# A change to a kernel

A Trainium2 kernel in raw Bass. Each change is traced through the code before it is run; then its result is given, and at the end why.

## The inputs

From the reference program:

~~~python
kernel_name = 'mk_flamingo_gated_d2_seqx_r4_af06a6'
~~~

The reference program's inputs, by name, type and shape:

~~~text
x: float32 [2, 1024, 256]
ctx_2048: float32 [2, 77, 512]
mask_BxS2_if0: int32 [2, 77]
g_xattn: float32 [2]
g_ffn: float32 [2]
L0_xattn_W_in: float32 [256, 256]
L0_xattn_b_in: float32 [256]
L0_xattn_g_res: float32 [256]
L0_xattn_g_init: float32 [512]
L0_ffn_Wr: float32 [256, 8]
L0_ffn_br: float32 [8]
L0_ffn_W1: float32 [8, 256, 1024]
L0_ffn_b1: float32 [8, 1024]
L0_ffn_W2: float32 [8, 1024, 256]
L0_ffn_b2: float32 [8, 256]
L1_xattn_w_qkv: float32 [768, 256]
L1_xattn_w_proj: float32 [256, 256]
L1_xattn_b_proj: float32 [256]
L1_ffn_gate_w: float32 [32, 256]
L1_ffn_w1: float32 [32, 256, 192]
L1_ffn_w3: float32 [32, 256, 192]
L1_ffn_w2: float32 [32, 192, 256]
L1_ffn_e_bias: float32 [32]
~~~

## The kernel

This version passes the check below. Parts that the changes do not touch are left out, as marked.

~~~python
from contextlib import ExitStack, contextmanager
import numpy as np
import concourse.bass as bass
from concourse import mybir
F32 = mybir.dt.float32
BF16 = mybir.dt.bfloat16
F16 = mybir.dt.float16
U32 = mybir.dt.uint32
I32 = mybir.dt.int32
ALU = mybir.AluOpType
ACT = mybir.ActivationFunctionType
AX = mybir.AxisListType
P = 128
B, S, D = 2, 1024, 256
DK = D // P
NTOK = B * S
NTILE = NTOK // P
# ... lines 18 to 24 left out
NT1 = (NTOK * K1 - E1) // P + E1
# ... lines 26 to 64 left out
    def __init__(self, eng, sem, carrier=None):
        self.eng, self.sem, self.base, self.k, self.it, self.per, self.carrier = eng, sem, 0, 0, None, 0, carrier
# ... lines 67 to 98 left out
def make_env(nc, ctx, a, out):
# ... lines 100 to 107 left out
    e.sem = new_semaphore
# ... lines 109 to 129 left out
    e.token_u = sb("token_u", [P, NT1 + RING1], U32)
    e.row_u = sb("row_u", [P, NT0], U32)
    e.slot_u = sb("slot_u", [P, NTILE, K1], U32)
    e.gate = sb("gate", [P, NTILE, K1])
# ... lines 134 to 140 left out
    e.ps = ctx.enter_context(nc.psum_tensor("ps", [P, 8, HB], F32))
# ... lines 142 to 144 left out
    e.y = [dram("y0", [NTOK * K0 + P, D]), dram("y1", [NT1 * P, D])]
# ... lines 146 to 169 left out
    e.raw.gate = carve(RAW0 + (6 + DK) * D * 4, [D])
# ... lines 171 to 189 left out
def prepare(e):
    nc, a, ps = e.nc, e.a, e.ps
    sem = e.sem
# ... lines 193 to 213 left out
    earlier = buf([CL])[0:CL]
# ... lines 215 to 236 left out
    with nc.Block() as block:
# ... lines 238 to 304 left out
        def _(act):
            def copies(first, end):
                for n in range(first, end):
                    rows, dst, scale = turn[n][1:]
                    act.wait_ge(tr_raw, n + 1)
                    if scale is None:
                        nc.scalar.activation(dst, ps[:, TRB + n % NTR, 0:rows], ACT.Copy).then_inc(tr_done, 1)
                    else:
                        nc.scalar.activation(dst, ps[:, TRB + n % NTR, 0:rows], ACT.Copy, scale=scale).then_inc(tr_done, 1)
# ... lines 314 to 373 left out
def load_small(e, eng):
    a, raw = e.a, e.raw
    for dst, src in (
# ... lines 377 to 380 left out
        (raw.gate[0:E1, :], a["L1_ffn_gate_w"]),
# ... lines 382 to 392 left out
def later_turns(e):
    turn, raw = [], e.raw
    for dk in range(DK):
# ... lines 396 to 399 left out
        turn.append((raw.gate[0:E1, dk * P:(dk + 1) * P], E1, e.gateT[:, dk, :]))
# ... lines 401 to 415 left out
def mix_and_score(e):
    nc, ps, sem = e.nc, e.ps, e.sem
    xn_ready, xT_raw, xT_ready = sem("mix_xn_ready"), sem("mix_xT_raw"), sem("mix_xT_ready")
# ... lines 419 to 435 left out
    with nc.Block() as block:
# ... lines 437 to 481 left out
        def _(pe):
            for s in range(STEPS_ALL):
                i = s
                if i < NTILE:
                    pe.wait_ge(xn_ready, i + 1)
                    if i >= 2:
                        pe.wait_ge(xT_ready, i - 1)
# ... lines 489 to 492 left out
                if 0 <= j < NTILE:
                    pe.wait_ge(xT_ready, j + 1)
# ... lines 495 to 521 left out
        def _(act):
            for s in range(STEPS_ALL):
                i = s
                if i < NTILE:
                    if i >= U:
                        act.wait_ge(xT_raw, i - U + 1)
                    nc.scalar.activation(xn[:, i % U, :], e.x[:, i, :], ACT.Identity, scale=e.rstd[:, i:i + 1], bias=e.shift[:, i:i + 1]).then_inc(xn_ready, 1)
                j = s - 1
                if 0 <= j < NTILE:
# ... lines 531 to 533 left out
                    nc.scalar.activation(xT[:, j % 2, :, :].rearrange("p k t -> p (k t)"), ps[:, XB + j % 2, 0:D], ACT.Copy).then_inc(xT_ready, 1)
# ... lines 535 to 539 left out
                if 0 <= i < NTILE:
# ... lines 541 to 545 left out
                    nc.scalar.activation(zn[:, i % R, :], e.x[:, i, :], ACT.Identity, scale=e.rstd[:, i:i + 1], bias=e.shift[:, i:i + 1]).then_inc(zn_ready, 1)
                j = s - BEHIND - 1
                if 0 <= j < NTILE:
# ... lines 549 to 551 left out
                    nc.scalar.activation(zT[:, j % 2, :, :].rearrange("p k t -> p (k t)"), ps[:, ZB + j % 2, 0:D], ACT.Copy).then_inc(zT_ready, 1)
def route(e, layer):
    nc, ps, sem = e.nc, e.ps, e.sem
    ne, kk, nt = ((E0, K0, NT0), (E1, K1, NT1))[layer]
# ... lines 556 to 572 left out
    N, NQ = NTILE * ne, NTILE * kk
# ... lines 574 to 578 left out
    chosen = buf([kk, NTILE, ne], BF16)
# ... lines 580 to 585 left out
    slot = buf([NTILE, kk]); slot_i = buf([NTILE, kk]).bitcast(I32)
    part_i = buf([NTILE, kk]).bitcast(I32); part = buf([NTILE, kk]); minus_part = buf([NTILE, kk])
    tile_i = part_i; tile_f = e.tile_f = buf([NTILE, kk])
    row1 = buf([NTILE, kk]); minus_row1 = buf([NTILE, kk])
    choice_rows = NTOK if layer == 0 else 0
    spare = buf([1])
    w = buf([NTILE, kk]); tot = buf([NTILE])
# ... lines 593 to 604 left out
    with nc.Block() as block:
        @block.gpsimd
        def _(pool):
            g_ = nc.gpsimd
            g_.iota(row1, pattern=[[P, NTILE], [choice_rows, kk]], base=1, channel_multiplier=1, allow_small_or_imprecise_dtypes=True)
            g_.iota(minus_row1, pattern=[[-P, NTILE], [-choice_rows, kk]], base=-1, channel_multiplier=-1, allow_small_or_imprecise_dtypes=True)
            g_.iota(spare, pattern=[[0, 1]], base=NTOK * kk + 1, channel_multiplier=1, allow_small_or_imprecise_dtypes=True).then_inc(pool_step, 1)
# ... lines 612 to 618 left out
        def _(act):
# ... lines 620 to 622 left out
            else:
                nc.scalar.activation(sig, e.logits, ACT.Exp, scale=-1.0).then_inc(act_out, 1)
            if layer == 0:
                act.wait_ge(tr_raw, 1)
                nc.scalar.activation(e.b1T, ps[:, TRB, 0:E0 * HK0], ACT.Copy)
# ... lines 628 to 631 left out
            for t in range(TURNS):
# ... lines 633 to 637 left out
                for u in range(WA[t % 2]):
# ... lines 639 to 642 left out
                    nc.scalar.activation(row_is[t % 2][:, u, :], off[t % 2][:, u, :], ACT.Relu, bias=rf[:, q:q + 1], scale=mrf[:, q:q + 1]).then_inc(row_ready, 1)
        @block.vector
        def _(dve):
# ... lines 646 to 659 left out
            if layer == 0:
                ch(v.tensor_tensor(w, top[:, :, 0:kk], bc(top[:, :, 0], kk), ALU.subtract))
                v.engine_nop().then_inc(act_in, 1)
            ch(v.tensor_copy(topf, topi))
            picked = [topf[:, :, k] for k in range(kk)]
            if layer == 1:
                v.tensor_tensor(lows, topf[:, :, 0:kk:2], topf[:, :, 1:kk:2], ALU.min)
                ch(v.tensor_tensor(highs, topf[:, :, 0:kk:2], topf[:, :, 1:kk:2], ALU.max))
# ... lines 668 to 674 left out
            for k in range(kk):
                v.tensor_tensor(chosen[:, k], e.iota[:, 0:ne].unsqueeze(1).broadcast_to([P, NTILE, ne]), bc(picked[k], ne), ALU.is_equal)
            ch(v.memset(tot, 0.0))
            for k in range(1, kk - 1):
                ch(v.tensor_tensor(maskb, maskb if k > 1 else chosen[:, 0], chosen[:, k], ALU.add))
            v.tensor_tensor(maskb, maskb if kk > 2 else chosen[:, 0], chosen[:, kk - 1], ALU.add).then_inc(mask_ready, 1)
            if layer == 0:
# ... lines 682 to 684 left out
                ch(v.scalar_tensor_tensor(e.gate[:, :, 0:kk], w, e.tg[:, 2:3], bc(tot, kk), ALU.mult, ALU.mult))
# ... lines 686 to 698 left out
            for k in range(kk):
# ... lines 700 to 787 left out
def experts0_to_router1(e):
    nc, ps, sem = e.nc, e.ps, e.sem
    gathered = [sem(f"e0_gathered{r}") for r in range(RING0)]
    x_turned, xT_ready = sem("e0_x_turned"), sem("e0_xT_ready")
# ... lines 792 to 796 left out
    ZEROS = NT1 * D // (NT0 - 1)
    assert ZEROS * (NT0 - 1) == NT1 * D
# ... lines 799 to 811 left out
    with nc.Block() as block:
# ... lines 813 to 835 left out
        def _(pe):
# ... lines 837 to 844 left out
            def up(j, r, turn):
                pe.wait_ge(w1_in[r % 2], turn * (RING0 // 2 * 16) + (r // 2 + 1) * 16)
                pe.wait_ge(xT_ready, j + 1)
# ... lines 848 to 857 left out
                    if k == 0:
                        pe.wait_ge(low_ready, j * HALF + HALF)
                    if k == HALF:
                        pe.wait_ge(high_ready, j * HALF + HALF)
                    last = nc.tensor.matmul(ps[:, YB + r % 2, 0:D], hT[:, r % 2, k, :], e.w2[:, ex, k, :], start=(k == 0), stop=(k == HK0 - 1))
                last.then_inc(y_raw, 1)
            def body(j, r, turn, first, last):
                up(j, r, turn)
                if not last:
                    turn_x(j + 1, (r + 1) % RING0, turn + (r + 1) // RING0)
                if not first:
                    down(j - 1, (r - 1) % RING0)
            turn_x(0, 0, 0)
            tile_loop(pe, NT0, RING0, body)
            down(NT0 - 1, (NT0 - 1) % RING0)
            project.tensor(pe)
            attention.tensor(pe)
            output.tensor(pe)
        @block.scalar
        def _(act):
            def copy_x(j, r):
                act.wait_ge(x_turned, j + 1)
                nc.scalar.activation(xT[:, r % 2].rearrange("p k t -> p (k t)"), ps[:, XB, 0:D], ACT.Copy).then_inc(xT_ready, 1)
            def body(j, r, turn, first, last):
                if not last:
                    copy_x(j + 1, (r + 1) % RING0)
                ex = act.value_load(e.expert[0:1, bass.ds(j, 1)], min_val=0, max_val=E0 - 1)
                act.wait_ge(h_raw, j * 2 + 1)
                if at_least(j, 2):
                    act.wait_ge(y_raw, j - 1)
                for k in range(HALF):
                    nc.scalar.activation(hT[:, r % 2, k, :], chunk(r, k), ACT.Relu, bias=e.b1T[:, bass.ds(ex * HK0 + k, 1)]).then_inc(low_ready, 1)
            copy_x(0, 0)
            tile_loop(act, NT0, RING0, body)
            project.scalar(act)
            attention.scalar(act)
            output.scalar(act)
        @block.vector
        def _(dve):
            v = nc.vector
            def out(j, r, turn, fresh):
                ex = dve.value_load(e.expert[0:1, bass.ds(j, 1)], min_val=0, max_val=E0 - 1)
                if not fresh:
                    dve.wait_ge(y_stored, j * 16 - (RING0 - 1) * 16)
                v.tensor_copy(e.rcol[:, r:r + 1], e.row_u[:, bass.ds(j, 1)])
                dve.wait_ge(y_raw, j + 1)
                v.tensor_tensor(e.ysb[:, r, :], ps[:, YB + r % 2, 0:D], e.b2bc[:, ex, :], ALU.add).then_inc(y_ready, 1)
            def next_column(j, r):
                if not isinstance(j, int) or j + RING0 < NT0:
                    dve.wait_ge(x_turned, j + 1)
                    token_column(e, dve, j + RING0, r, tcol_ready)
            def body(j, r, turn, first, last):
                ex = dve.value_load(e.expert[0:1, bass.ds(j, 1)], min_val=0, max_val=E0 - 1)
                dve.wait_ge(h_raw, j * 2 + 2)
                if at_least(j, 2):
                    dve.wait_ge(y_raw, j - 1)
                for k in range(HALF, HK0):
                    v.tensor_scalar(hT[:, r % 2, k, :], chunk(r, k), e.b1T[:, bass.ds(ex * HK0 + k, 1)], 0.0, ALU.add, ALU.max).then_inc(high_ready, 1)
                if not last:
                    next_column(j + 1, (r + 1) % RING0)
                if not first:
                    out(j - 1, (r - 1) % RING0, turn if r else turn - 1, isinstance(j, int) and j <= RING0)
            for j in range(RING0):
                token_column(e, dve, j, j, tcol_ready)
            v.memset(zero, 0.0).then_inc(zero_set, 1)
            next_column(0, 0)
            tile_loop(dve, NT0, RING0, body)
            out(NT0 - 1, (NT0 - 1) % RING0, (NT0 - 1) // RING0, False)
            project.vector(dve)
            attention.vector(dve)
            output.vector(dve)
def experts1(e):
    nc, ps, sem = e.nc, e.ps, e.sem
    kk = K1
    gathered = [sem(f"e1_gathered{r}") for r in range(XRING)]
    w13_in = [sem(f"e1_w13_in{r}") for r in range(RING1)]
    x_turned, xT_ready = sem("e1_x_turned"), sem("e1_xT_ready")
    gu_raw, silu_ready, h_ready = sem("e1_gu_raw"), sem("e1_silu_ready"), sem("e1_h_ready")
    y_raw, y_ready, carrier = sem("e1_y_raw"), sem("e1_y_ready"), sem("e1_carrier")
    y_stored = [sem(f"e1_y_stored{r}") for r in range(RING1)]
# ... lines 938 to 943 stand in the diff
    hT = e.carve(o, [2, 2, P], base=e.scr); o += 2 * 2 * P * 4
    assert o <= E1_SCRATCH
    XB, GB, UB, YB = 0, 2, 4, 6
    LAG_Y = RING1 + 2
    NQ = NTILE * kk
    xg = e.carve(XG_AT, [XRING, D])
    scores = e.carve(YG_AT, [kk, NTILE * E1])
    w = e.carve(YG_AT + kk * NTILE * E1 * 4, [NTILE, kk])
    tot = e.carve(YG_AT + kk * NTILE * E1 * 4 + NQ * 4, [NTILE])
    latest = e.carve(YG_AT + kk * NTILE * E1 * 4 + NQ * 4 + NTILE * 4, [1])[0:NQ]
    rows = [e.carve(at, [D]) for at in range(YG_AT, LOGITS1_AT - D * 4 + 1, D * 4)]
    rows += [e.carve(at, [D], base=e.scr) for at in range(E1_SCRATCH, NTILE * D * 4, D * 4)]
    rows += [e.xg[:, r, :] for r in range(RING1)]
    rows += [e.carve(LOGITS1_AT + n * D * 4, [D]) for n in range(2)]
# ... lines 958 to 963 stand in the diff
        @block.gpsimd
        def _(pool):
            for j in range(NT1):
                n = max(j - XRING + 1, -(-(j - XHEAD) * 2 // 3))
                if n > 0:
                    pool.wait_ge(x_turned, n)
                    pool.sem_inc(carrier, 1)
                pool.indirect_dma_start(out=xg[:, j % XRING, :], out_offset=None, in_=e.xn[1],
                                        in_offset=bass.IndirectOffsetOnAxis(ap=e.token_u[:, j:j + 1], axis=0)).then_inc(gathered[j % XRING], 16)
            pool.wait_ge(need_ready, 1)
            pool.sem_inc(carrier, 1)
            for k in range(kk):
                for i in range(NTILE):
                    if k < kk - 1:
                        q = i * kk + k
                        last_tile = pool.value_load(e.need[0:1, q:q + 1], min_val=RING1 + 1, max_val=NT1 + RING1)
                        pool.wait_ge(y_ready, last_tile)
                        pool.sem_inc(carrier, 1)
                    elif i == 0:
                        pool.wait_ge(y_ready, NT1 + RING1)
                        pool.sem_inc(carrier, 1)
                    pool.indirect_dma_start(out=yg(i, k), out_offset=None, in_=e.y[1],
                                            in_offset=bass.IndirectOffsetOnAxis(ap=e.slot_u[:, i, k:k + 1], axis=0)).then_inc(got[k][i // 2], 16)
        @block.sync
        def _(sp):
            def load(j, r):
                ex = sp.value_load(e.expert[0:1, j:j + 1], min_val=0, max_val=E1 - 1)
                if j >= RING1:
                    sp.wait_ge(gu_raw, (j - RING1) * 2 + 2)
                for at, name in ((0, "L1_ffn_w1"), (I1, "L1_ffn_w3")):
                    sp.dma_start(e.w13[:, r, :, at:at + I1], e.a[name][bass.ds(ex, 1)].rearrange("e (k p) i -> p (e k) i", p=P)).then_inc(w13_in[r], 16)
            def store(j, r):
                sp.wait_ge(y_ready, j + 1)
                sp.dma_start(e.y[1][j * P:(j + 1) * P, :], e.ysb[:, r, :]).then_inc(y_stored[r], 16)
            for j in range(NT1):
                load(j, j % RING1)
                if j >= LAG_Y:
                    store(j - LAG_Y, (j - LAG_Y) % RING1)
            for j in range(NT1 - LAG_Y, NT1):
                store(j, j % RING1)
        @block.tensor
        def _(pe):
            def turn_x(j):
                pe.wait_ge(gathered[j % XRING], j // XRING * 16 + 16)
                for k in range(DK):
                    last = nc.tensor.transpose(ps[:, XB + j % 2, k * P:(k + 1) * P], xg[:, j % XRING, k * P:(k + 1) * P], e.ident[:])
                last.then_inc(x_turned, 1)
            def gate_up(j, r):
                pe.wait_ge(w13_in[r], j // RING1 * 32 + 32)
                pe.wait_ge(xT_ready, j + 1)
                for n in range(3):
                    for k in range(DK):
                        ins = nc.tensor.matmul(chunk(j, n), e.w13[:, r, k, n * P:(n + 1) * P], xT[:, j % 2, k, :], start=(k == 0), stop=(k == DK - 1))
                    if n != 1:
                        ins.then_inc(gu_raw, 1)
            def down(j):
                ex = pe.value_load(e.expert[0:1, j:j + 1], min_val=0, max_val=E1 - 1)
                if j >= 2:
                    pe.wait_ge(y_ready, j - 1)
                pe.wait_ge(h_ready, j + 1)
                for k, n in enumerate((IA, IB_PAD)):
                    last = nc.tensor.matmul(ps[:, YB + j % 2, 0:D], hT[0:n, j % 2, k, :], e.w2b[0:n, ex, k, :], start=(k == 0), stop=(k == 1))
                last.then_inc(y_raw, 1)
            nc.tensor.transpose(ps[0:NQ, YB, 0:P], e.tile_f.rearrange("p i k -> p (i k)"), e.ident[:]).then_inc(need_raw, 1)
            for j in range(2):
                turn_x(j)
            for j in range(NT1):
                if j >= 2:
                    pe.wait_ge(h_ready, j - 1)
                gate_up(j, j % RING1)
                if j == 1:
                    pe.wait_ge(need_max, 1)
                    nc.tensor.transpose(ps[0:1, YB + 1, 0:NQ], latest, e.ident[0:NQ, 0:NQ]).then_inc(need_raw, 1)
                if j == 2:
                    pe.wait_ge(e.w2_in, 32 * (E1 // W2_TURN))
                    pe.wait_ge(need_ready, 1)
                if j >= 2:
                    down(j - 2)
                if j < NT1 - 2:
                    turn_x(j + 2)
            for j in (NT1 - 2, NT1 - 1):
                down(j)
        @block.scalar
        def _(act):
            def copy_x(j):
                act.wait_ge(x_turned, j + 1)
                if j >= 2:
                    act.wait_ge(gu_raw, (j - 2) * 2 + 2)
                nc.scalar.activation(xT[:, j % 2].rearrange("p k t -> p (k t)"), ps[:, XB + j % 2, 0:D], ACT.Copy).then_inc(xT_ready, 1)
            for j in range(2):
                copy_x(j)
            for j in range(NT1):
                if j >= 2:
                    act.wait_ge(h_ready, j - 1)
                act.wait_ge(gu_raw, j * 2 + 1)
                nc.scalar.activation(silu[:, j % 2, 0, :], chunk(j, 0), ACT.Silu).then_inc(silu_ready, 1)
                act.wait_ge(gu_raw, j * 2 + 2)
# ... lines 1061 to 1066 stand in the diff
                act.dma_start(o[:, i, :], e.x[:, i, :]).then_inc(stored, 16)
            act.wait_ge(stored, 16 * NTILE)
        @block.vector
        def _(dve):
            v = nc.vector
            ch = Chain(dve, gate_step)
            def out(j):
                r = j % RING1
                if j >= RING1:
                    dve.wait_ge(y_stored[r], j // RING1 * 16)
                if j >= NT1:
                    v.engine_nop().then_inc(y_ready, 1)
                else:
                    dve.wait_ge(y_raw, j + 1)
                    v.tensor_copy(e.ysb[:, r, :], ps[:, YB + j % 2, 0:D]).then_inc(y_ready, 1)
            v.memset(hT[IB:IB_PAD, :, 1, :], 0.0)
            for k in range(kk):
                ins = v.tensor_tensor(scores[:, k].rearrange("p (i e) -> p i e", e=E1), e.chosen[:, k], e.sig, ALU.mult)
            ch(ins)
            for k in range(kk):
                ins = v.tensor_reduce(w[:, :, k], scores[:, k].rearrange("p (i e) -> p i e", e=E1), AX.X, ALU.add)
            ch(ins)
            ch(v.tensor_reduce(tot, w, AX.X, ALU.add))
            ch(v.reciprocal(tot, tot))
            ch(v.scalar_tensor_tensor(e.gate[:], w, e.tg[:, 3:4], tot.unsqueeze(2).broadcast_to([P, NTILE, kk]), ALU.mult, ALU.mult))
            dve.wait_ge(need_raw, 1)
            v.tensor_reduce(latest, ps[0:NQ, YB, 0:P], AX.X, ALU.max).then_inc(need_max, 1)
            for j in range(NT1):
                if j == 2:
                    dve.wait_ge(need_raw, 2)
                    v.tensor_scalar(e.need[:], ps[0:1, YB + 1, 0:NQ], float(RING1 + 1), None, ALU.add).then_inc(need_ready, 1)
                dve.wait_ge(silu_ready, j * 2 + 2)
                if j >= 2:
                    dve.wait_ge(y_raw, j - 1)
                v.tensor_tensor(hT[0:IB, j % 2, 0, :], chunk(j, 1)[IB:P], silu[0:IB, j % 2, 0, :], ALU.mult)
                v.tensor_tensor(hT[IB:P, j % 2, 0, :], chunk(j, 2)[0:IB], silu[IB:P, j % 2, 0, :], ALU.mult)
                v.tensor_tensor(hT[0:IB, j % 2, 1, :], chunk(j, 2)[IB:P], silu[0:IB, j % 2, 1, :], ALU.mult).then_inc(h_ready, 1)
                if j >= 2:
# ... lines 1105 to 1120 stand in the diff
        def buf(shape, dt=F32):
            got = e.carve(at[0], shape, dt)
            at[0] += int(np.prod(shape)) * (2 if dt in (BF16, F16) else 4)
            assert at[0] <= end, (at[0], end)
            return got
        return buf
    k_at = TOP - GH * (KEYS + 1) * 2
    assert k_at >= e.free0
    q_aug0 = place(e.b2_at, e.wqkv_at)([2, GH, HB], BF16)
    k_aug0 = place(k_at, TOP)([GH, KEYS + 1], BF16)
    v_at = ATT0 + B * MT * D * 4
    e.v_all = place(ATT0, v_at)([B, MT, D])
    buf = place(v_at, e.b2_at)
    e.xn_a = buf([4, D]); e.xT_a = buf([2, DK, HB]); e.parts = [buf([4, 3, HB], BF16), e.carve(0, [4, 3, HB], BF16, base=e.scr)]; e.left = buf([4, HB])
    buf = place(v_at, e.b2_at)
    e.q_aug = [q_aug0, buf([2, GH, HB], BF16)]
    e.k_aug = [k_aug0, buf([GH, KEYS + 1], BF16)]
    prob1 = buf([GH, HB])
    e.v_g = [buf([MT, GH, HD + 1]) for _ in range(2)]
    e.oT = buf([HB])
    buf = place(e.wqkv_at, k_at)
    e.prob = [buf([GH, HB]), prob1]
    e.mx = buf([2 * GH, TPB // 2, 3]).rearrange("p (c h) t k -> p c h t k", c=2); e.row_max = buf([GH, TPB // 2]); e.neg_all = buf([P], BF16); e.rest = buf([GH, TPB // 2]); e.negT = buf([P], BF16)
    e.neg = e.neg_all[:, 0:3 * GH * TPB // 2].rearrange("p (n h t) -> p n h t", n=3, h=GH)
    e.rec = buf([TPB // 2, GH])
    e.sums = buf([TPB // 2, GH, HD + 1])
    e.att = e.carve(0, [NTILE, D], base=e.scr)
def combine_and_project(e, y_ready, y_stored):
    nc, ps, sem, a = e.nc, e.ps, e.sem, e.a
    step, var_ready, std_ready, shift_ready = (sem("qkv_" + n) for n in ("step", "var", "std", "shift"))
    xn_ready, xT_raw, xT_ready, v_raw, v_done = (sem("qkv_" + n) for n in ("xn_ready", "xT_raw", "xT_ready", "v_raw", "v_done"))
    unit_raw, part0, left1, part1, unit_done = (sem("qkv_" + n) for n in ("unit_raw", "part0", "left1", "part1", "unit_done"))
    stored = e.qkv_stored = [[sem(f"qkv_stored{n}_{u}") for u in range(4)] for n in range(2)]
    e.loaded = [sem(f"at_loaded{u}") for u in range(2)]
    e.q2_loaded = [sem(f"at_q2_loaded{u}") for u in range(2)]
    e.unit_done = unit_done
    U = 4
    CH = NTOK // HB
    kp = e.kp.rearrange("c (k p) b t -> k p b c t", p=P)
    SCALE = (float(HD) ** -0.5, 1.0)
    XB, VB, UB = 0, 2, 4
    kk = K0
    got = [sem(f"qkv_got{i}") for i in range(NTILE)]
    summed, added = sem("qkv_summed"), sem("qkv_added")
    yg = e.carve(YG0, [NTILE, kk, D])
    wturn = later_turns(e)
    w_raw, w_done = sem("qkv_w_raw"), sem("qkv_w_done")
    NTR = 4
    def gpsimd(pool):
        def third_parts(c, w):
            for n in range(4):
                pool.wait_ge(part1, (c + 1) * 4 + n + 1)
                nc.gpsimd.tensor_tensor(e.parts[c % 2][:, n, 2, 0:w], e.left[:, n, 0:w], e.parts[c % 2][:, n, 1, 0:w], ALU.subtract).then_inc(unit_done, 1)
        third_parts(-1, CL)
        for c in range(CH):
            third_parts(c, HB)
    def sync(sp):
        sp.wait_ge(y_stored, 16 * NT0)
        y = e.y[0][0:NTOK * kk, :].rearrange("(k i p) d -> p i k d", k=kk, p=P)
        for i in range(NTILE):
            sp.dma_start(yg[:, i, :, :], y[:, i, :, :]).then_inc(got[i], 16)
        for n in range(4):
            sp.wait_ge(unit_done, n + 1)
            sp.dma_start(kp[n % DK, :, n // DK, :, 0:CL], e.parts[1][:, n, :, 0:CL]).then_inc(stored[1][n], 16)
        for c in range(CH - 1):
            store_chunk(e, sp, c)
            if (c + 1) * HB == S:
                for n in range(4):
                    sp.wait_ge(stored[0][n], 16 * (c // 2 + 1))
                    sp.wait_ge(stored[1][n], 16 * (1 + (c + 1) // 2))
                load_group(e, sp, 0, 0)
    def tensor(pe):
        for n, (src, rows, dst) in enumerate(wturn):
            if n >= NTR:
                pe.wait_ge(w_done, n - NTR + 1)
            nc.tensor.transpose(ps[:, XB + n % NTR, 0:rows], src, e.ident[0:rows, 0:rows]).then_inc(w_raw, 1)
        pe.wait_ge(w_done, len(wturn))
        pe.wait_ge(y_ready, NT0)
        for n in range(4):
            nc.tensor.transpose(ps[:, UB + n, 0:CL], e.ctx[:, n // DK, (n % DK) * P:(n % DK + 1) * P], e.ident[0:CL, 0:CL]).then_inc(unit_raw, 1)
        def turn(c):
            for u in range(U):
                i = c * U + u
                pe.wait_ge(xn_ready, i + 1)
                if i >= 2:
                    pe.wait_ge(xT_ready, i - 1)
# ... lines 1207 to 1210 left out
        for c in range(CH):
            for u in range(U):
                i = c * U + u
                pe.wait_ge(xT_ready, i + 1)
# ... lines 1215 to 1226 left out
    def scalar(act):
        for n, (src, rows, dst) in enumerate(wturn):
            act.wait_ge(w_raw, n + 1)
            nc.scalar.activation(dst, ps[:, XB + n % NTR, 0:rows], ACT.Copy).then_inc(w_done, 1)
# ... lines 1231 to 1233 left out
        def norm(c):
            act.wait_ge(shift_ready, c + 1)
            for u in range(U):
# ... lines 1237 to 1239 left out
                nc.scalar.activation(e.xn_a[:, u, :], e.x[:, i, :], ACT.Identity, scale=e.rstd[:, i:i + 1], bias=e.shift[:, i:i + 1]).then_inc(xn_ready, 1)
        def copy(c):
            for u in range(U):
                i = c * U + u
                act.wait_ge(xT_raw, i + 1)
                nc.scalar.activation(e.xT_a[:, c % 2, :, u * P:(u + 1) * P], ps[:, XB + i % 2, 0:D].rearrange("p (k t) -> p k t", k=DK), ACT.Copy).then_inc(xT_ready, 1)
        def first_parts(c, w):
            for n in range(4):
# ... lines 1248 to 1251 left out
                nc.scalar.activation(e.parts[c % 2][:, n, 0, 0:w], ps[:, UB + n, 0:w], ACT.Copy, scale=SCALE[n // DK] if c >= 0 else 1.0).then_inc(part0, 1)
        def second_parts(c, w):
            for n in range(4):
                act.wait_ge(left1, (c + 1) * 4 + n + 1)
                nc.scalar.activation(e.parts[c % 2][:, n, 1, 0:w], e.left[:, n, 0:w], ACT.Copy).then_inc(part1, 1)
# ... lines 1257 to 1270 left out
    def vector(dve):
# ... lines 1272 to 1276 left out
        def combined(c, tiles):
            for i in tiles:
                dve.wait_ge(got[i], 16)
                v.scalar_tensor_tensor(e.x[:, i, :], yg[:, i, 0, :], e.gate[:, i, 0:1], e.x[:, i, :], ALU.mult, ALU.add).then_inc(summed, 1)
            for i in tiles:
                dve.wait_ge(summed, i + 1)
                v.scalar_tensor_tensor(e.x[:, i, :], yg[:, i, 1, :], e.gate[:, i, 1:2], e.x[:, i, :], ALU.mult, ALU.add).then_inc(added, 1)
            for i in tiles:
                dve.wait_ge(added, i + 1)
# ... lines 1286 to 1331 left out
def store_chunk(e, sp, c):
    qp = e.qp.rearrange("c (k p) t -> k p c t", p=P)
    kp = e.kp.rearrange("c (k p) b t -> k p b c t", p=P)
    b, t0 = divmod(c * HB, S)
# ... lines 1336 to 1366 left out
def attend(e, project):
    nc, ps, sem = e.nc, e.ps, e.sem
# ... lines 1369 to 1376 left out
    half_out, half_inverted, half_done = (sem("at_half_" + n) for n in ("out", "inverted", "done"))
# ... lines 1378 to 1507 left out
    def tensor(pe):
# ... lines 1509 to 1513 left out
        def maximum(g, u, c, n, pos, before):
            th, k = divmod(n, 2)
            t, h = divmod(th, GH)
# ... lines 1517 to 1548 left out
        def score(g, u, s, h):
            c, mt = divmod(s, MT)
# ... lines 1551 to 1560 left out
        for pos in range(MAXES + BEFORE):
            c, n = divmod(pos, MAXES)
# ... lines 1563 to 1614 left out
    def scalar(act):
        odds = Odds()
        def out(count):
            act.wait_ge(pv_done, count * MT)
            nc.scalar.activation(e.oT, ps[:, AB, :], ACT.Copy).then_inc(half_out, 1)
        def turned(count):
# ... lines 1621 to 1624 left out
            nc.scalar.activation(e.sums, o[:, :, :, 0:HD + 1], ACT.Copy).then_inc(misc_done, 1)
# ... lines 1626 to 1649 left out
    def vector(dve):
# ... lines 1651 to 1654 left out
        def maximum(c, n, pos, before):
            th, k = divmod(n, 2)
            t, h = divmod(th, GH)
# ... lines 1658 to 1707 left out
        for pos in range(MAXES + BEFORE):
            c, n = divmod(pos, MAXES)
# ... lines 1710 to 1724 left out
def project_and_score(e, attention):
    nc, ps, sem = e.nc, e.ps, e.sem
# ... lines 1727 to 1777 left out
    def scalar(act):
        for s in range(STEPS_ALL):
            j = s - 1
            if 0 <= j < NTILE:
# ... lines 1782 to 1784 left out
                nc.scalar.activation(aT[:, j % 2, :, :].rearrange("p k t -> p (k t)"), ps[:, AB + j % 2, 0:D], ACT.Copy).then_inc(aT_ready, 1)
# ... lines 1786 to 1790 left out
            if 0 <= i < NTILE:
                if i % CHUNK == 0:
                    act.wait_ge(shift_ready, i // CHUNK + 1)
                nc.scalar.activation(zn[:, i, :], e.x[:, i, :], ACT.Identity, scale=e.rstd[:, i:i + 1], bias=e.shift[:, i:i + 1]).then_inc(zn_ready, 1)
            j = s - BEHIND - 1
            if 0 <= j < NTILE:
# ... lines 1797 to 1799 left out
                nc.scalar.activation(zT[:, j % 2, :, :].rearrange("p k t -> p (k t)"), ps[:, ZB + j % 2, 0:D], ACT.Copy).then_inc(zT_ready, 1)
# ... lines 1801 to 1852 left out
~~~

## The check

Each version is built for the chip and then run in the instruction-level simulator with its race detector on. The run must end, and the outputs must be finite and agree with the reference within bounds. A version can fail by a data race, a semaphore race, a deadlock, NaN or inf, wrong values, a read of memory that it has not written, or a refusal by the build. The simulator fills memory that was never written with NaN and refuses most reads of bytes that still belong to an earlier tile. The race detector takes semaphore waits and drains, with what follows from them, as order. Queue order serves between TensorE's matmuls and transposes, except in the row-tile case below; on another engine it does not order a compute instruction's write after an earlier compute instruction's read, whatever the distance. It also counts as data races, when nothing orders them, two engines on one PSUM bank and 32-partition quadrant, reads included; two matmuls from different row tiles of one tiling mode into one bank and quadrant; and two Pool instructions in which different Q7 cores both read or both write the same 16 partitions, the cores being counted from each operand's start partition. A wait on an engine's compute instruction covers its earlier compute instructions. Most reads of SBUF or PSUM bytes last written under another tensor's name are refused, padding included.

## Change 1, to the kernel above

~~~diff
--- before.py
+++ after.py
@@ -938,6 +938,7 @@
     need_raw, need_max, need_ready = sem("e1_need_raw"), sem("e1_need_max"), sem("e1_need_ready")
     got = [[sem(f"e1_got{k}_{p}") for p in range(NTILE // 2)] for k in range(kk)]
     gate_step, summed, added, stored = sem("e1_gate_step"), sem("e1_summed"), sem("e1_added"), sem("e1_stored")
+    weighed = sem("e1_weighed")
     o = 0
     xT = e.carve(o, [2, DK, P], base=e.scr); o += 2 * DK * P * 4
     silu = e.carve(o, [2, 2, P], base=e.scr); o += 2 * 2 * P * 4
@@ -958,6 +959,9 @@
     assert len(rows) >= NQ, len(rows)
     def yg(i, k):
         return rows[k * NTILE + i]
+    WB = 6
+    def weighted(n):
+        return ps[:, n // 2 % WB, n % 2 * D:n % 2 * D + D]
     def chunk(j, n):
         return ps[:, GB + j % 2, 0:P] if n == 0 else ps[:, UB + j % 2, (n - 1) * P:n * P]
     with nc.Block() as block:
@@ -1061,6 +1065,16 @@
                 nc.scalar.activation(silu[0:IB, j % 2, 1, :], chunk(j, 1)[0:IB], ACT.Silu).then_inc(silu_ready, 1)
                 if j < NT1 - 2:
                     copy_x(j + 2)
+            act.wait_ge(xT_ready, NT1)
+            act.wait_ge(h_ready, NT1)
+            for k in range(kk - 1):
+                for i in range(NTILE):
+                    n = k * NTILE + i
+                    if i % 2 == 0:
+                        act.wait_ge(got[k][i // 2], 32)
+                    if n >= 2 * WB:
+                        act.wait_ge(summed, n - 2 * WB + 1)
+                    nc.scalar.activation(weighted(n), yg(i, k), ACT.Copy, scale=e.gate[:, i, k:k + 1]).then_inc(weighed, 1)
             o = e.out.rearrange("b (t p) d -> p (b t) d", p=P)
             for i in range(NTILE):
                 act.wait_ge(added, i + 1)
@@ -1105,16 +1119,22 @@
                     out(j - 2)
             for j in range(NT1 - 2, NT1 + RING1):
                 out(j)
-            def add(i, k):
-                done = (k * NTILE + i) - NTILE + 1
+            def add_weighted(i, k):
+                n = k * NTILE + i
                 if k > 0:
-                    dve.wait_ge(summed, done)
-                v.scalar_tensor_tensor(e.x[:, i, :], yg(i, k), e.gate[:, i, k:k + 1], e.x[:, i, :], ALU.mult, ALU.add).then_inc(summed if k < kk - 1 else added, 1)
-            for k in range(kk):
-                for p in range(NTILE // 2):
-                    dve.wait_ge(got[k][p], 32)
-                    add(2 * p, k)
-                    add(2 * p + 1, k)
+                    dve.wait_ge(summed, n - NTILE + 1)
+                dve.wait_ge(weighed, n + 1)
+                v.tensor_tensor(e.x[:, i, :], weighted(n), e.x[:, i, :], ALU.add).then_inc(summed, 1)
+            def add_last(i, k):
+                dve.wait_ge(summed, k * NTILE + i - NTILE + 1)
+                v.scalar_tensor_tensor(e.x[:, i, :], yg(i, k), e.gate[:, i, k:k + 1], e.x[:, i, :], ALU.mult, ALU.add).then_inc(added, 1)
+            for k in range(kk - 1):
+                for i in range(NTILE):
+                    add_weighted(i, k)
+            for p in range(NTILE // 2):
+                dve.wait_ge(got[kk - 1][p], 32)
+                add_last(2 * p, kk - 1)
+                add_last(2 * p + 1, kk - 1)
 def attention_buffers(e):
     def place(start, end):
         at = [start]
~~~

### Trace

1. The hunks in order:
 - Hunk 1 adds a semaphore, `weighed`.
 - Hunk 2 adds `WB = 6` and `weighted(n)`, a view of PSUM bank `n // 2 % WB`, columns `n % 2 * D` to `+ D`.
 - Hunk 3 (scalar) adds two waits, `xT_ready` and `h_ready` at `NT1`. It then adds a loop over `kk - 1` choices and `NTILE` tiles that waits on `got` and `summed`, writes `weighted(n)` from `yg(i, k)` scaled by `e.gate`, and increments `weighed`.
 - Hunk 4 (vector) replaces `add` by `add_weighted` for all but the last choice, and `add_last` for the last. The `got` waits for the early choices leave the vector engine; `summed` and `added` are incremented as before.

2. Shapes and operands. `NTOK = 2048`, `NTILE = 16`, `D = 256`. `ps` is `[P, 8, HB]` in F32. In the projection, four tiles of 128 make one chunk of `HB` (`u * P:(u + 1) * P`, `U = 4`), so `HB` is 512 and a bank is 2 KiB.
 - `weighted(0)` is bank 0 columns 0 to 255, and `weighted(1)` is bank 0 columns 256 to 511.
 - `weighted(2)` starts bank 1, `weighted(11)` ends bank 5, and `weighted(12)` is bank 0 columns 0 to 255 again.
 - The scalar engine writes fp32 to PSUM with a `[P, 1]` scale, which is legal. The vector add has one PSUM input and one SBUF input, and the Trainium skill's PSUM page allows at most one from PSUM. Nothing is out of bounds.

3. Do the new writes meet leftovers of the expert loop in banks 0 to 5?
 - Banks 0 and 1 (`XB`) hold the turned x. They are written by TensorE and read by `copy_x` on the scalar engine. `act.wait_ge(xT_ready, NT1)` covers all the copies, each of which came after its `x_turned`.
 - Banks 2 to 5 (`GB`, `UB`) are written by `gate_up` and read by the Silu activations and by the three vector multiplies. The last multiply of each j increments `h_ready`, so `act.wait_ge(h_ready, NT1)` covers the vector reads, and those come after the matmuls through `silu_ready`, which followed `gu_raw`.
 - `down` for the last tiles uses banks 6 and 7, and so do `out` and the need transposes. `WB = 6` keeps clear of them. This suspicion closes.

4. Is the scalar operand `e.gate` ready for the scalar engine? It is written by `ch(v.scalar_tensor_tensor(e.gate[:], ...))` before the vector loop. The wait on `h_ready` at `NT1` is on a later vector compute instruction, and a wait on an engine's compute instruction covers its earlier compute instructions. Closed. `yg(i, k)` is written by the gather that increments `got[k][i // 2]`; two gathers of 16 make 32, and `act.wait_ge(got[k][i // 2], 32)` on even i covers both tiles of the pair.

5. Semaphore counts. For k = 0 the vector engine waits only for `weighed >= n + 1` and increments `summed`. For n = 16 it waits for `summed >= 1`, the add of tile 0 at k = 0, so `e.x[:, 0, :]` is read after its last write. The last choice waits for `summed >= (kk - 1) * 16 + i - 15`, and at i = 15 that is `(kk - 1) * 16`, exactly the total of increments. `added` gets 16 increments, which the final store loop waits for. One engine increments each of `weighed`, `summed` and `added`, so no wait can be met by a different producer.

6. Can the two engines block each other? The scalar engine waits at n = 12 for `summed >= 1`, which the vector engine gives after `weighed >= 1`, already issued. At n it needs add n - 12, and that add needs `weighed >= n - 11`, from earlier writes. The gathers depend on `y_ready`, which the vector engine finishes incrementing in `out` before its adds; `out` depends on the stores by the sync engine, not on the scalar engine's new loop. The scalar engine's expert work all comes before the loop. No cycle.

7. Is each bank held by one engine at a time? The buffer handover is counted per tile, but two tiles share a bank. First trip: the scalar engine writes `weighted(0)`, giving `weighed = 1`, then n = 1. At n = 1, i is odd, so there is no `got` wait; `n >= 2 * WB` is false, so there is no `summed` wait. It writes bank 0, columns 256 to 511, on all 128 partitions. The vector engine at n = 0 runs `dve.wait_ge(weighed, n + 1)`, that is `weighed >= 1`, and reads bank 0, columns 0 to 255. That wait covers the write of tile 0 only.

8. Does another wait order the write of tile 1 against the read of tile 0? On the vector side, before this read come `out(j)` waits on `y_stored` and `y_raw`, which depend on sync and TensorE. None follows from the scalar engine's n = 1 write. On the scalar side, n = 1 waits on nothing new from the vector engine after `h_ready` at `NT1` and `got[0][0]`, both of which come before the vector add. So the two are unordered, on the same bank and all four quadrants. Disjoint columns do not help: the PSUM page of the Trainium skill states that two engines on one bank and quadrant collide whatever the columns, and that the error is raised rather than arbitrated.

9. The first pair might be far apart in time, because the vector engine can still be in the tail of `out` when the scalar engine fills banks. The reuse is checked for that reason. At n = 12 the scalar engine waits for `summed >= 12 - 12 + 1 = 1`, the add of tile 0. It then writes bank 0 columns 0 to 255. The vector engine meanwhile goes on to n = 1, waiting for `weighed >= 2`, long met, and for k = 0 nothing else, and reads bank 0 columns 256 to 511. If the scalar engine is held at the twelve-slot limit, `summed` reaching 1 releases exactly these two together. The same recurs at n = 14 (`summed >= 3`, bank 1) while add 3 reads bank 1, and at every even n up to the last choice. At odd n = 13 the wait `summed >= 2` frees the whole of bank 0 from its older reads, but add 12 needs only `weighed >= 13`, so it may overlap the write of n = 13.

10. The last choice uses `yg` directly from SBUF with `got[kk - 1][p]` at 32, and does not touch PSUM. It reads `e.gate` written by its own engine, behind `Chain` waits. No further fault there.

11. Weighing. Layout, legality, data dependencies, counts and progress all hold. The handover of halves of a bank does not: write of `weighted(1)` against read of `weighted(0)`, and write of `weighted(12)` against read of `weighted(1)`, are two engines on one bank and quadrant with no wait between. The first is unordered on every schedule by the semaphore values alone. The forecast is a data race on a PSUM bank, met in the first pair or at the first reuse.

Verdict before the run: it fails with a data race (chance of passing: 4 in 100).

### Result

The version failed with a data race.

~~~text
PsumBankConflict: PSUM bank conflict (core 0): DVE READ(ps) and the earlier Activation WRITE(ps) both use PSUM bank 0, partitions 0-31, and nothing orders them: the earlier instruction is Activation instruction #1387 and engine DVE is only synchronized with Activation instructions through #1386.
Prior Instruction I-20205 : ACT Activation out=[dt.float32@ps_set+256:[[4096, 128], [1, 256]]] in=[dt.float32@arena_set+26880:[[40960, 128], [1, 256]], 0, dt.float32@gate_set+4:[[64, 128], [1, 1]], 0] func=ActivationFunctionType.Copy  update:S[e1_weighed]++1
Current Instruction I-21130 : DVE TensorTensor wait:S[e1_weighed]>=1 out=[dt.float32@x_resident_set:[[4096, 128], [1, 256]]] in=[dt.float32@ps_set:[[4096, 128], [1, 256]], dt.float32@x_resident_set:[[4096, 128], [1, 256]]] op=AluOpType.add  update:S[e1_summed]++1
~~~

## Trying a fix

Steps 7 and 8 found it: Activation #1387 writes `ps_set+256`, `weighted(1)`; the DVE add's `e1_weighed >= 1` reaches only #1386. Step 9's reuse has the same slip. Both waits must count the whole bank: two writes before reading, two adds before refilling.

~~~diff
--- before.py
+++ after.py
@@ -1074,5 +1074,5 @@
                         act.wait_ge(got[k][i // 2], 32)
                     if n >= 2 * WB:
-                        act.wait_ge(summed, n - 2 * WB + 1)
+                        act.wait_ge(summed, n // 2 * 2 - 2 * WB + 2)
                     nc.scalar.activation(weighted(n), yg(i, k), ACT.Copy, scale=e.gate[:, i, k:k + 1]).then_inc(weighed, 1)
             o = e.out.rearrange("b (t p) d -> p (b t) d", p=P)
@@ -1124,5 +1124,5 @@
                 if k > 0:
                     dve.wait_ge(summed, n - NTILE + 1)
-                dve.wait_ge(weighed, n + 1)
+                dve.wait_ge(weighed, n // 2 * 2 + 2)
                 v.tensor_tensor(e.x[:, i, :], weighted(n), e.x[:, i, :], ALU.add).then_inc(summed, 1)
             def add_last(i, k):
~~~

Tiles 0 and 1 are read after `weighed >= 2`, and bank 0 is refilled at n = 12 and 13 after `summed >= 2`. Progress holds: at even n the scalar engine needs add n - 11, which needs `weighed >= n - 10`, while n writes are issued. `NTILE` is even, so no pair stays half filled. The remaining risk is a second fault in the first handover from the expert loop, whose waits step 3 found complete. Chance of passing: 93 in 100.

The patched version passed the check.

The run confirms that two pair-wide waits suffice under this check; the patched version was not run on a chip. The patch cures the fault and adds no order beyond the bank rule. It gives up overlap inside a pair: the even tile's add now waits for the odd tile's write, and a refill waits for both adds. At odd n the `summed` wait only repeats the even one's value. Neither line was run alone. The printed code shows no other place to mend.

## Why change 1 failed

The deciding rule is two engines on one bank and quadrant, given by the check and by the PSUM page of the Trainium skill. That page says disjoint columns still collide, ScalarE and VectorE included, with error 1004 and mostly wrong data for the reader (a write that collides only with a read landed intact), so the fault is real on a chip whenever the accesses overlap. The kernel before the change added straight from `yg` in SBUF, so its adds used no PSUM bank.

The trace in hindsight. Steps 7 and 8 decided it, and both hold. Step 2 inferred `HB` = 512 without its definition; the `ps` partition step of 4096, eight banks of 512, confirms it. Step 9's reuse hazard, the n = 12 write against the n = 1 read, follows from the printed waits but was not seen in a run, since the check stopped at the first pair. The patched version lacks it, as the n = 12 write waits for `summed >= 2`, the adds of both tiles. Step 10's `Chain` waits rest on left-out lines.

To carry over. When two engines use one PSUM bank and 32-partition quadrant, reads included, check that the waits order each access of the one against each access of the other, both on filling and on reuse, because disjoint columns do not separate the engines.
